# A change to a kernel

A Trainium2 kernel in raw Bass. Each change is traced through the code before it is run; then its result is given, and at the end why.

## The inputs

From the reference program:

~~~python
kernel_name = 'mk_seq_postln_d1_jaxref_r4_a786d5'
_drawn_inputs = setup_inputs
def setup_inputs(seed: int=0):
    np.random.seed(seed)
    _w = jnp.asarray
    def _L0_attn_setup():
        import jax, jax.numpy as jnp
        import numpy as np
        B, N, E, H = (2, 512, 256, 16)
        D = E // H
        LN_EPS = 1e-05
        key = jax.random.key(seed)
        k1, k2 = jax.random.split(key)
        x = jax.random.normal(k1, (B, N, E), dtype=jnp.float32)
        gamma = jnp.ones((E,), dtype=jnp.float32)
        beta = jnp.zeros((E,), dtype=jnp.float32)
        w_qkv = jax.random.normal(k2, (3 * E, E), dtype=jnp.float32) * E ** (-0.5)
        return {'x': x, 'gamma': gamma, 'beta': beta, 'w_qkv': w_qkv}
    _L0_attn_in = _L0_attn_setup()
    def _L0_ffn_setup():
        import jax, jax.numpy as jnp
        import numpy as np
        D_IN, D_HID = (256, 1024)
        def _ternary(key, shape):
            return jax.random.randint(key, shape, -1, 2).astype(jnp.float32)
        def _tlin(x, w, s):
            return jnp.einsum('bsi,oi->bso', x, w) * s
        key = jax.random.key(seed)
        ks = jax.random.split(key, 12)
        inv = lambda fan: 1.0 / np.sqrt(fan).astype(np.float32)
        return {'x': jax.random.normal(ks[0], (4, 512, D_IN), dtype=jnp.float32), 'w1_w': _ternary(ks[1], (D_HID, D_IN)), 'w1_s': jax.random.uniform(ks[2], (D_HID,), dtype=jnp.float32) * inv(D_IN), 'w2_w': _ternary(ks[3], (D_HID, D_IN)), 'w2_s': jax.random.uniform(ks[4], (D_HID,), dtype=jnp.float32) * inv(D_IN), 'h1_w': _ternary(ks[5], (D_HID, D_HID)), 'h1_s': jax.random.uniform(ks[6], (D_HID,), dtype=jnp.float32) * inv(D_HID), 'h2_w': _ternary(ks[7], (D_HID, D_HID)), 'h2_s': jax.random.uniform(ks[8], (D_HID,), dtype=jnp.float32) * inv(D_HID), 'w3_w': _ternary(ks[9], (D_IN, D_HID)), 'w3_s': jax.random.uniform(ks[10], (D_IN,), dtype=jnp.float32) * inv(D_HID)}
    _L0_ffn_in = _L0_ffn_setup()
    _d = {'L0_attn_x': _L0_attn_in['x'], 'L0_attn_gamma': _L0_attn_in['gamma'], 'L0_attn_beta': _L0_attn_in['beta'], 'L0_attn_w_qkv': _L0_attn_in['w_qkv'], 'L0_ffn_w1_w': _L0_ffn_in['w1_w'], 'L0_ffn_w1_s': _L0_ffn_in['w1_s'], 'L0_ffn_w2_w': _L0_ffn_in['w2_w'], 'L0_ffn_w2_s': _L0_ffn_in['w2_s'], 'L0_ffn_h1_w': _L0_ffn_in['h1_w'], 'L0_ffn_h1_s': _L0_ffn_in['h1_s'], 'L0_ffn_h2_w': _L0_ffn_in['h2_w'], 'L0_ffn_h2_s': _L0_ffn_in['h2_s'], 'L0_ffn_w3_w': _L0_ffn_in['w3_w'], 'L0_ffn_w3_s': _L0_ffn_in['w3_s']}
    _x0 = _d['L0_attn_x']
    _d['L0_attn_x'] = jax.random.normal(jax.random.fold_in(jax.random.key(seed), 1), (1, 4096, 256), dtype=_x0.dtype)
    del _x0
    return _d
def setup_inputs(seed=0):
    import zlib
    import numpy as np
    out = dict(_drawn_inputs(seed))
    spreads = {'L0_attn_gamma': (1.0, 0.2), 'L0_attn_beta': (0.0, 0.1)}
    factors = {'L0_ffn_w1_w': 8.0,
     'L0_ffn_w1_s': 8.0,
     'L0_ffn_w2_w': 8.0,
     'L0_ffn_w2_s': 8.0,
     'L0_ffn_h1_w': 8.0,
     'L0_ffn_h1_s': 8.0,
     'L0_ffn_h2_w': 8.0,
     'L0_ffn_h2_s': 8.0,
     'L0_ffn_w3_w': 8.0,
     'L0_ffn_w3_s': 8.0}
    for name, (base, spread) in spreads.items():
        noise = np.random.default_rng([zlib.crc32(name.encode()), seed]).standard_normal(out[name].shape)
        drawn = base * np.exp(spread * noise) if base else spread * noise
        out[name] = jnp.asarray(drawn.astype(out[name].dtype))
    for name, factor in factors.items():
        out[name] = (out[name] * factor).astype(out[name].dtype)
    return out
~~~

## The kernel

This version passes the check below. Parts that the changes do not touch are left out, as marked.

~~~python
import concourse.bass as bass
from concourse import mybir
from contextlib import ExitStack
fp32 = mybir.dt.float32
fp32r = mybir.dt.float32r
bf16 = mybir.dt.bfloat16
int32 = mybir.dt.int32
ALU = mybir.AluOpType
ACT = mybir.ActivationFunctionType
AX = mybir.AxisListType
S, E, H, FF = 4096, 256, 16, 1024
D = E // H
P = 128
EC, FC = E // P, FF // P
QB = 512
NJ = S // QB
TI = QB // P
G, GH = 4, 4
GE = GH * D
LOW_BITS = 12
WC = 2048
EPS = 1e-5
MASK = -1e30
# ... lines 24 to 30 stand in the diff
    return TI * (j + 1)
TBASE = [sum(tiles_of(i) for i in range(j)) for j in range(NJ + 1)]
NT = TBASE[NJ]
def max_unit(j, n):
    h, rest = divmod(n, TI * (j + 1))
    i, c = divmod(rest, j + 1)
    return h, i, c, QB if c < j else P * (i + 1)
# ... lines 38 to 43 stand in the diff
        self.base = {J: sum(units_of(i) for i in maxima if i < J) for J in maxima}
        ahead = [(J, n) for J in maxima for n in range(units_of(J))]
        self.work, at = {}, 0
        for j in steps:
            for t in range(tiles_of(j)):
                self.work[j, t] = ([], [])
        for j in steps:
            T = tiles_of(j)
            goal = min(len(ahead), sum(1 for J, _ in ahead if J <= j + 1) + LEAD[j])
            first = NEXT_MAX_AT if j == NJ - 1 else 0
            begin, stop = at, T - STOP[j]
            for t in range(T):
                upto = begin + (goal - begin) * max(0, min(t + 1, stop) - first) // (stop - first)
                self.work[j, t][0].extend(ahead[at:upto])
                for J, n in ahead[at:upto]:
                    if n == units_of(J) - 1:
                        self.work[j, t][1].append(("max", J))
                if t == ACC_AT and j > 0:
                    self.work[j, t][1].append(("acc", j - 1))
                for J, where in preps.items():
                    if where == (j, t):
# ... lines 65 to 93 stand in the diff
        return self.prep_count(J) if self.steps else 1
    def max_count(self, J):
        return 1 + self.maxima.index(J)
ACC_AT = 1
LEAD = [21, 12, 8, 8, 14, 8, 0, GH * TI * 3]
STOP = [0, 0, 0, 0, 0, 0, 2, 0]
NEXT_MAX_AT = 19
WITHIN = {J: (J - 3, {3: 0, 4: 6, 5: 4, 6: 2, 7: 3}[J]) for J in range(3, NJ)}
START_ORDER = [("qk", NEXT), ("stat", 3), ("qk", NEXT + 1), ("norm", 3), ("qk", NEXT + 2), ("stat", 4), ("norm", 4),
               ("v", NEXT), ("stat", 5), ("norm", 5), ("v", NEXT + 1), ("stat", 6), ("norm", 6), ("v", NEXT + 2),
               ("stat", 7), ("norm", 7), ("max", NEXT), ("max", NEXT + 1)]
STAGED = 3
STAGING = slice(4 * QB, (4 + STAGED) * QB)
STAGED_HEADS = (1, 2)
START = Plan([], {NEXT: None, NEXT + 1: None, NEXT + 2: None}, [NEXT, NEXT + 1])
GROUP = Plan(range(NJ), {**WITHIN, NEXT: (NJ - 1, 4), NEXT + 1: (NJ - 1, 14), NEXT + 2: (NJ - 1, 22)},
             list(range(2, NEXT + 2)))
LAST = Plan(range(NJ), WITHIN, list(range(2, NJ)))
def block_kernel(nc, x, gamma, beta, wqkv, w1, s1, w2, s2, h1w, h1s, h2w, h2s, w3, s3, out):
    with ExitStack() as ctx:
        def sb(name, shape, dt=fp32):
            return ctx.enter_context(nc.sbuf_tensor(name, shape, dt))
# ... lines 116 to 118 left out
        QS = sb("QS", [P, NQ, GH, QB], fp32r)
        early = [QS[:, n, :, :].rearrange("p h q -> p (h q)").rearrange("p (c f) -> p c f", c=w.shape[0] // P)
                 for n, w in enumerate((w1, w2, w3))]
        early_load = [ctx.enter_context(nc.semaphore(f"early_load{n}")) for n in range(3)]
        low_bits = sb("low_bits", [1, 1], int32)
        banks = [ctx.enter_context(nc.psum_tensor(f"bank{i}", [P, 512], fp32)) for i in range(8)]
        with ExitStack() as own:
            def sba(name, shape, dt=fp32):
                return own.enter_context(nc.sbuf_tensor(name, shape, dt))
            xnT = sba("xnT", [P, EC, S])
            KS = sba("KS", [P, GH, S], fp32r)
            V = sba("V", [P, S // P, GH, VW])
            qscale = sba("qscale", [P, 1])
            mask = sba("mask", [P, P], bf16)
            ident16 = sba("ident16", [P, P], bf16)
            PR = sba("PR", [P, NPB, GH, QB])
            norm = Normaliser(nc, own, xres, ident, eps, xnT, PR, banks)
            norm.begin(nc, x, gamma, beta, V, qscale, mask, ident16)
            attend(nc, norm, PR, wqkv, xres, ident, xnT, KS, QS, V, qscale, mask, ident16, banks,
                   (w1, w2, h1w, h2w, w3), low_bits, tuple(zip(early, (w1, w2, w3), early_load)))
        inexact = nc.values_load(low_bits[0:1, 0:1], min_val=0, max_val=2 ** LOW_BITS - 1)
        with nc.If(inexact == 0):
            nc.all_engine_barrier()
            feed_forward_exact(nc, w1, s1, w2, s2, h1w, h1s, h2w, h2s, w3, s3, out, xres, ident, eps, banks,
                               QS, early, early_load)
        with nc.Else():
            nc.all_engine_barrier()
            feed_forward(nc, w1, s1, w2, s2, h1w, h1s, h2w, h2s, w3, s3, out, xres, ident, eps, banks)
def clear(nc, sems):
    for s in sems:
        nc.gpsimd.sem_clear(s)
# ... lines 150 to 156 stand in the diff
        def sb(name, shape, dt=fp32):
            return ctx.enter_context(nc.sbuf_tensor(name, shape, dt))
        self.xres, self.ident, self.eps, self.xnT, self.banks = xres, ident, eps, xnT, banks
        self.xn = PR[:, 0, :, :].rearrange("p h q -> p (h q)").rearrange("p (s i e) -> p s i e", s=2, i=TI)
        self.gb = sb("gb", [P, 2, EC])
        self.stats = sb("stats", [P, TI, 6])
        self.mv = sb("mv", [P, TI, 2])
        self.std = sb("std", [P, TI, 1])
        self.rstd = sb("rstd", [P, TI, 1])
        self.const_load = sem("const_load")
        self.x_load = [sem(f"x_load{c}") for c in range(NJ)]
        self.zeroed = sem("zeroed")
        self.consts = sem("consts")
# ... lines 170 to 175 left out
        self.xnt_ready = sem("xnt_ready")
        self.xnt_done = sem("xnt_done")
# ... lines 178 to 181 left out
        dve.wait_ge(self.stat_done, 2 * TI * c + TI)
        for i in range(TI):
            dve.bn_aggr(self.mv[:, i, :], self.stats[:, i, :]).then_inc(self.stat_done, 1)
    def scale(self, dve, c):
        dve.wait_ge(self.std_done, c + 1)
        dve.reciprocal(self.rstd[:, :, :], self.std[:, :, :]).then_inc(self.rstd_done, 1)
        dve.wait_ge(self.rstd_done, c + 1)
        if c >= 2:
            dve.wait_ge(self.xnt_ready, EC * (c - 1))
        for i in range(TI):
            dve.tensor_scalar(self.xn[:, c % 2, i, :], self.xres[:, TI * c + i, :], self.mv[:, i, 0:1],
                              self.rstd[:, i, :], ALU.subtract, ALU.mult).then_inc(self.xn_done, 1)
    def deviation(self, act, c):
# ... lines 195 to 206 stand in the diff
            last.then_inc(self.xnt_ready, 1)
    def copy(self, act, c):
        for f in range(EC):
            act.wait_ge(self.xnt_ready, EC * c + f + 1)
            act.activation(self.xnT[:, f, QB * c:QB * (c + 1)], self.bank(c, f)[:, :], ACT.Identity,
                           scale=self.gb[:, 0, f:f + 1], bias=self.gb[:, 1, f:f + 1]).then_inc(self.xnt_done, 1)
    def fill(self, pool, KS, QS, stacked, staging, staged_heads):
        pool.memset(QS[ROWS:P, :, :, :].bitcast(fp32), 0.0).then_inc(self.filled, 1)
        parts = [KS[ROWS:P, h:h + 1, :] for h in range(GH) if h not in staged_heads]
        parts += [KS[ROWS:P, h:h + 1, 0:staging.start] for h in staged_heads]
        parts += [KS[ROWS:P, h:h + 1, staging.stop:S] for h in staged_heads]
        for n, part in enumerate(parts):
            pool.wait_ge(self.filled, n + 1)
            pool.memset(part.bitcast(fp32), 1.0).then_inc(self.filled, 1)
        pool.wait_ge(stacked, 16 * 32)
        for n, h in enumerate(staged_heads):
            pool.wait_ge(self.filled, len(parts) + n + 1)
            pool.memset(KS[ROWS:P, h:h + 1, staging].bitcast(fp32), 1.0).then_inc(self.filled, 1)
    def begin(self, nc, x, gamma, beta, V, qscale, mask, ident16):
        ident, eps, zeroed, consts = self.ident, self.eps, self.zeroed, self.consts
        with ExitStack() as ctx:
            block = ctx.enter_context(nc.Block())
            @block.sync
            def _(sp):
                sp.dma_start(self.gb[:, 0, :], gamma).then_inc(self.const_load, 16)
                sp.dma_start(self.gb[:, 1, :], beta).then_inc(self.const_load, 16)
                for c in range(NJ):
                    sp.dma_start(self.xres[:, TI * c:TI * (c + 1), :],
                                 x[0, QB * c:QB * (c + 1), :].rearrange("(t p) e -> p t e", p=P))\
                      .then_inc(self.x_load[c], 16)
            @block.gpsimd
            def _(pool):
                pool.memset(ident[:, :], 0.0).then_inc(zeroed, 1)
                pool.memset(mask[:, :], 0.0).then_inc(zeroed, 1)
# ... lines 241 to 245 left out
                pool.affine_select(out=mask[:, :], in_=mask[:, :], compare_op=ALU.is_ge, fill=MASK, base=0,
# ... lines 247 to 262 left out
            def _(dve):
# ... lines 264 to 267 left out
                dve.tensor_copy(ident16[:, :], ident[:, :]).then_inc(self.cast_done, 1)
# ... lines 269 to 273 left out
def attend(nc, norm, PR, wqkv, xres, ident, xnT, KS, QS, V, qscale, mask, ident16, banks, ff_weights, low_bits, early):
    with ExitStack() as ctx:
        sems = []
        def sem(name):
            sems.append(ctx.enter_context(nc.semaphore(name)))
            return sems[-1]
        def sb(name, shape, dt=fp32):
            return ctx.enter_context(nc.sbuf_tensor(name, shape, dt))
        wg = sb("wg", [P, EC, 3 * GE])
        qk_hi = sb("qk_hi", [P, QB], fp32r)
        qk_lo = sb("qk_lo", [P, QB], fp32r)
        acc_sb = sb("acc_sb", [P, QB])
        pm = sb("pm", [P, GH * TI, NJ])
        rowmax = sb("rowmax", [P, GH * TI])
        mneg = sb("mneg", [P, 2, GH * TI], fp32r)
        mrow = sb("mrow", [2 * GH * TI, P], fp32r)
        recip = sb("recip", [P, TI, GH, 1])
        attn = sb("attn", [P, TI, GH, D])
        low_row = sb("low_row", [1, P])
        low_part = sb("low_part", [P, 1])
# ... lines 294 to 300 stand in the diff
        lo_done = sem("lo_done")
        stacked = sem("stacked")
        v_ready = sem("v_ready")
        v_done = sem("v_done")
        mx_ready = sem("mx_ready")
        mx_done = sem("mx_done")
        rowmax_done = sem("rowmax_done")
        mneg_hi = sem("mneg_hi")
        mneg_done = sem("mneg_done")
        mt_ready = sem("mt_ready")
        mrow_done = sem("mrow_done")
        max_stacked = sem("max_stacked")
        st_ready = sem("st_ready")
        exp_done = sem("exp_done")
        av_done = sem("av_done")
        acc_done = sem("acc_done")
        at_ready = sem("at_ready")
        recip_done = sem("recip_done")
        attn_done = sem("attn_done")
        res_done = sem("res_done")
        first_chunk = sem("first_chunk")
        chunk_load = [sem(f"chunk_load{i}") for i in range(2)]
        or_done = sem("or_done")
# ... lines 324 to 334 stand in the diff
        def hi_part(plan, J):
            return staged(plan, J, STAGED_HEADS[0], qk_hi)
        def lo_part(plan, J):
            return staged(plan, J, STAGED_HEADS[1], qk_lo)
        def ring_bank(plan, *use):
            return RING[plan.bank[use]]
        def tile_count(j, t):
            return TBASE[j] + t + 1
        def weight_chunks():
            for w in ff_weights:
                r = WC // w.shape[1]
                for at in range(0, w.shape[0], P * r):
                    yield w[at:at + P * r, :].rearrange("(p r) f -> p (r f)", r=r).bitcast(int32)
        n_chunks = len(list(weight_chunks()))
        def program(g, plan):
            block = ctx_g.enter_context(nc.Block())
            @block.sync
            def _(sp):
                def load_weights():
                    if NJ - 1 in plan.preps:
                        sp.wait_ge(v_ready, plan.prep_count(NJ - 1))
                    sp.dma_start(wg[:, :, :], wqkv[bass.ds(g + 1, 1), :, :].rearrange("o p (c f) -> p (o c) f", c=EC))\
                      .then_inc(wg_load, 16)
                def stack(j, part, rows_q, rows_k, count=1):
                    for r in rows_q:
                        for h in range(GH):
                            sp.dma_start(QS[r * D:(r + 1) * D, j % NQ:j % NQ + count, h, :].bitcast(fp32),
                                         part[h * D:(h + 1) * D, :].bitcast(fp32)
                                         .rearrange("p (c q) -> p c q", c=count)).then_inc(stacked, 16)
                    for r in rows_k:
                        for h in range(GH):
                            sp.dma_start(KS[r * D:(r + 1) * D, h, QB * j:QB * (j + count)].bitcast(fp32),
                                         part[GE + h * D:GE + (h + 1) * D, :].bitcast(fp32)).then_inc(stacked, 16)
                def stack_block(J):
                    sp.wait_ge(hi_done, plan.prep_count(J))
                    stack(J % NJ, qk_hi, (0, 2), (0, 1))
                    sp.wait_ge(lo_done, plan.prep_count(J))
                    stack(J % NJ, qk_lo, (1, 3), (2, 3))
                def stack_max(J):
                    j = J % NJ
                    sp.wait_ge(mrow_done, plan.max_count(J))
                    for part in range(2):
                        sp.dma_start(QS[MROW + part:MROW + part + 1, j % NQ, :, :].bitcast(fp32),
                                     mrow[part * GH * TI:(part + 1) * GH * TI, :].bitcast(fp32)).then_inc(max_stacked, 16)
                if not plan.steps:
                    load_weights()
                    sp.wait_ge(hi_done, STAGED)
                    stack(0, KS[:, STAGED_HEADS[0], STAGING], (0, 2), (0, 1), STAGED)
                    sp.wait_ge(lo_done, STAGED)
                    stack(0, KS[:, STAGED_HEADS[1], STAGING], (1, 3), (2, 3), STAGED)
                    for J in plan.maxima:
                        stack_max(J)
                for j in plan.steps:
                    for t in range(tiles_of(j)):
                        if (j, t) == (NJ - 3, 0) and NEXT in plan.preps:
                            load_weights()
                        for kind, J in plan.work[j, t][1]:
                            if kind == "qk":
                                stack_block(J)
                            if kind == "max":
                                stack_max(J)
                if plan is LAST:
                    sp.wait_ge(v_ready, plan.prep_count(NJ - 1))
                    for n, chunk in enumerate(weight_chunks()):
# ... lines 399 to 411 left out
            def _(pool):
                if not plan.steps:
                    norm.fill(pool, KS, QS, stacked, STAGING, STAGED_HEADS)
                if plan is LAST:
                    pool.wait_ge(st_ready, st_count(NJ - 1, 0, 0))
# ... lines 417 to 421 left out
            def _(act):
                def high_part(J):
                    count = plan.prep_count(J)
                    act.wait_ge(qk_ready, count)
                    if plan.steps and count > 1:
                        act.wait_ge(stacked, 16 * 32 * (count - 1))
                    act.activation(hi_part(plan, J), ring_bank(plan, "qk", J)[:, :], ACT.Copy, scale=qscale[:, :]).then_inc(hi_done, 1)
                def copy_v(J):
                    j, count = J % NJ, plan.prep_count(J)
                    act.wait_ge(v_ready, count)
                    act.activation(V[:, TI * j:TI * (j + 1), :, 0:D],
                                   ring_bank(plan, "v", J)[:, 0:TI * GE].rearrange("p (i h d) -> p i h d", i=TI, h=GH),
                                   ACT.Copy).then_inc(v_done, 1)
                def copy_max(J):
                    count = plan.max_count(J)
                    act.wait_ge(mt_ready, count)
                    if count > 1:
                        act.wait_ge(max_stacked, 32 * (count - 1))
                    act.activation(mrow[:, :], ring_bank(plan, "max", J)[0:2 * GH * TI, 0:P], ACT.Copy).then_inc(mrow_done, 1)
                def copy_acc(j):
# ... lines 442 to 444 left out
                    act.activation(acc_sb[:, :], ACC[:, :], ACT.Copy).then_inc(acc_done, 1)
                if not plan.steps:
                    for kind, J in START_ORDER:
                        if kind == "stat":
                            norm.deviation(act, J)
                        if kind == "norm":
                            norm.copy(act, J)
                        if kind == "qk":
                            high_part(J)
                        if kind == "v":
                            copy_v(J)
                        if kind == "max":
                            copy_max(J)
                for j in plan.steps:
                    for t in range(tiles_of(j)):
                        off = max(0, P * (t - TI * j))
                        for h in range(GH):
# ... lines 462 to 468 stand in the diff
                        for kind, J in plan.work[j, t][1]:
                            if kind != "acc":
                                {"qk": high_part, "v": copy_v, "max": copy_max}[kind](J)
                if plan.steps:
                    copy_acc(NJ - 1)
            @block.vector
            def _(dve):
                def split(J):
                    count = plan.prep_count(J)
                    dve.wait_ge(hi_done, count)
                    if plan.steps and count > 1:
                        dve.wait_ge(stacked, 16 * 32 * (count - 1))
                    dve.scalar_tensor_tensor(out=lo_part(plan, J), in0=ring_bank(plan, "qk", J)[:, :], scalar=qscale[:, :],
                                             in1=hi_part(plan, J).bitcast(fp32), op0=ALU.mult, op1=ALU.subtract)\
                       .then_inc(lo_done, 1)
                def maximum(J, n):
                    h, i, c, width = max_unit(J % NJ, n)
                    v = plan.base[J] + n
                    dve.wait_ge(mx_ready, v + 1)
                    dve.reduce_max(pm[:, h * TI + i, c:c + 1], ring_bank(plan, "unit", J, n)[:, 0:width], AX.X)\
                       .then_inc(mx_done, 1)
                def row_maximum(J):
                    j, count = J % NJ, plan.max_count(J)
                    dve.wait_ge(mx_done, plan.base[J] + units_of(J))
                    dve.tensor_reduce(rowmax[:, :], pm[:, :, 0:j + 1], axis=AX.X, op=ALU.max).then_inc(rowmax_done, 1)
                    dve.wait_ge(rowmax_done, count)
                    if count > 1:
                        dve.wait_ge(mt_ready, count - 1)
                    dve.tensor_scalar(mneg[:, 0, :], rowmax[:, :], -1.0, None, ALU.mult).then_inc(mneg_hi, 1)
                    dve.wait_ge(mneg_hi, count)
# ... lines 499 to 501 left out
                def attention_out(j):
                    dve.wait_ge(at_ready, j + 1)
                    sums = ring_bank(plan, "acc", j)[:, :].rearrange("p (i h w) -> p i h w", i=TI, h=GH)
                    dve.reciprocal(recip[:, :, :, :], sums[:, :, :, D:D + 1]).then_inc(recip_done, 1)
                    dve.wait_ge(recip_done, j + 1)
                    dve.tensor_tensor(attn[:, :, :, :], sums[:, :, :, 0:D],
                                      recip[:, :, :, :].broadcast_to([P, TI, GH, D]), ALU.mult).then_inc(attn_done, 1)
# ... lines 509 to 528 left out
                if not plan.steps:
                    for kind, J in START_ORDER:
                        if kind == "stat":
                            norm.statistics(dve, J)
                        if kind == "norm":
                            norm.scale(dve, J)
                        if kind == "qk":
                            split(J)
                        if kind == "max":
                            for n in range(units_of(J)):
                                maximum(J, n)
                            row_maximum(J)
                for j in plan.steps:
                    for t in range(tiles_of(j)):
                        units, passes = plan.work[j, t]
                        for J, n in units:
                            maximum(J, n)
                            if n == units_of(J) - 1:
                                row_maximum(J)
                        for kind, J in passes:
                            if kind == "acc":
                                attention_out(J)
                            if kind == "qk":
                                split(J)
                if plan is LAST:
                    test_weights()
                if plan.steps:
                    attention_out(NJ - 1)
# ... lines 557 to 566 stand in the diff
                        pe.wait_ge(lo_done, plan.prep_count(j))
                    if kind == "v":
                        pe.wait_ge(v_done, plan.prep_count(j))
                    if kind == "max":
                        pe.wait_ge(mrow_done, plan.max_count(j))
                    if kind == "acc":
                        pe.wait_ge(attn_done, j + 1)
                def project_qk(J):
                    j = J % NJ
                    if J == NEXT:
                        pe.wait_ge(wg_load, 16)
                    ring_free("qk", J)
                    for c in range(EC):
                        last = pe.matmul(ring_bank(plan, "qk", J)[:, :], wg[:, c, 0:2 * GE], xnT[:, c, QB * j:QB * (j + 1)],
                                         start=(c == 0), stop=(c == EC - 1))
                    last.then_inc(qk_ready, 1)
                def project_v(J):
                    j = J % NJ
                    ring_free("v", J)
                    for i in range(TI):
                        at = QB * j + P * i
                        for c in range(EC):
                            last = pe.matmul(ring_bank(plan, "v", J)[:, GE * i:GE * (i + 1)], xnT[:, c, at:at + P],
                                             wg[:, c, 2 * GE:3 * GE], start=(c == 0), stop=(c == EC - 1))
                    last.then_inc(v_ready, 1)
                def maximum(J, n):
                    j = J % NJ
# ... lines 594 to 597 left out
                    ring_free("unit", J, n)
                    diagonal = c == j
                    bank = ring_bank(plan, "unit", J, n)
                    last = pe.matmul(bank[:, 0:width], QS[0:MROW, j % NQ, h, P * i:P * (i + 1)],
                                     KS[0:MROW, h, QB * c:QB * c + width], start=True, stop=not diagonal)
                    if diagonal:
                        last = pe.matmul(bank[:, width - P:width], ident16[:, :], mask[:, :],
                                         start=False, stop=True)
                    last.then_inc(mx_ready, 1)
                def transpose_max(J):
                    ring_free("max", J)
                    pe.wait_ge(mneg_done, plan.max_count(J))
                    pe.transpose(ring_bank(plan, "max", J)[0:2 * GH * TI, 0:P], mneg[:, :, :].rearrange("p a n -> p (a n)").bitcast(fp32),
                                 ident[:, :]).then_inc(mt_ready, 1)
                def score(j, t, h):
# ... lines 613 to 630 stand in the diff
                    off = max(0, P * (t - TI * j))
                    if t == 0:
                        if j >= 1:
                            pe.wait_ge(acc_done, j)
                        if j in plan.preps:
                            pe.wait_ge(v_done, plan.prep_count(j))
                    pe.wait_ge(exp_done, st_count(j, t, GH - 1))
                    for h in range(GH):
                        last = pe.matmul(ACC[VW * h:VW * (h + 1), off:QB], V[:, t, h, :], PR[:, t % NPB, h, off:QB],
                                         start=(t == 0), stop=(t == tiles_of(j) - 1))
                    last.then_inc(av_done, 1)
                def transpose_acc(j):
                    ring_free("acc", j)
                    pe.wait_ge(acc_done, j + 1)
                    for i in range(TI):
                        last = pe.transpose(ring_bank(plan, "acc", j)[:, P * i:P * (i + 1)], acc_sb[:, P * i:P * (i + 1)], ident[:, :])
                    last.then_inc(at_ready, 1)
                if not plan.steps:
                    for kind, J in START_ORDER:
                        if kind == "norm":
                            norm.transpose(pe, J)
                        if kind == "qk":
                            project_qk(J)
                        if kind == "v":
                            project_v(J)
                        if kind == "max":
                            if J == NEXT:
                                pe.wait_ge(norm.filled, 1 + GH + len(STAGED_HEADS))
                            for n in range(units_of(J)):
                                maximum(J, n)
                            transpose_max(J)
                last_tile = None
                for j in plan.steps:
                    for t in range(tiles_of(j)):
# ... lines 665 to 671 stand in the diff
                        last_tile = j, t
                        for kind, J in passes:
                            {"qk": project_qk, "v": project_v, "max": transpose_max, "acc": transpose_acc}[kind](J)
                if plan.steps:
                    product(*last_tile)
                    transpose_acc(NJ - 1)
        with ExitStack() as ctx_g:
            program(-1, START)
        clear(nc, sems)
        with nc.Fori(0, G - 1) as g:
            with ExitStack() as ctx_g:
                program(g, GROUP)
            clear(nc, sems)
        with ExitStack() as ctx_g:
            program(G - 1, LAST)
def feed_forward_exact(nc, w1, s1, w2, s2, h1w, h1s, h2w, h2s, w3, s3, out, xres, ident, eps, banks,
                       QS, early, early_load):
    with ExitStack() as ctx:
        sems = []
        def sem(name, kept=False):
            s = ctx.enter_context(nc.semaphore("e_" + name))
            if not kept:
                sems.append(s)
            return s
        def sb(name, shape, dt=fp32):
            return ctx.enter_context(nc.sbuf_tensor("e_" + name, shape, dt))
        NB = 4
        NR, NTMP = 6, 4
        RING, TB = banks[0:NR], banks[6:8]
# ... lines 701 to 709 left out
        hid = sb("hid", [P, 2, 2, FC, QB], fp32r)
        tmp = sb("tmp", [P, NTMP, QB])
# ... lines 712 to 744 left out
        def unit(T, n):
            return UNITS * T + n
        def program(b):
            block = ctx_b.enter_context(nc.Block())
            @block.sync
            def _(sp):
                for v, s in enumerate((s1, s2, h1s, h2s)):
# ... lines 752 to 763 left out
            def _(act):
# ... lines 765 to 770 left out
                def copy_x1T(T):
                    for f in range(EC):
                        act.wait_ge(x1t_ready, EC * T + f + 1)
                        act.activation(x1T[:, 0, f, :], TB[f][:, :], ACT.Copy).then_inc(x1t_hi, 1)
                def gated_hi(T, o):
                    act.wait_ge(glu_done, FC * T + o + 1)
                    act.activation(hid[:, T % 2, 0, o, :], tmp[:, unit(T, o) % NTMP, :], ACT.Copy).then_inc(hi_done, 1)
# ... lines 778 to 783 left out
                for T in range(NB):
                    for o in range(FC):
                        act.wait_ge(glu_ready, FC * T + o + 1)
                        tmp_free(unit(T, o))
                        act.activation(tmp[:, unit(T, o) % NTMP, :], RING[2 * (o % 3)][:, :], ACT.Silu,
# ... lines 789 to 792 left out
                    for n in range(2 * FC):
                        u = unit(T, FC + n)
                        act.wait_ge(hid_ready, 2 * FC * T + n + 1)
                        tmp_free(u)
                        act.activation(tmp[:, u % NTMP, :], RING[(4 + n) % NR][:, :], ACT.Gelu,
# ... lines 798 to 807 left out
            def _(dve):
# ... lines 809 to 830 left out
                def x1T_low(T):
                    for f in range(EC):
                        dve.wait_ge(x1t_hi, EC * T + f + 1)
# ... lines 834 to 839 left out
                def y_read(T):
                    if T > 0:
                        dve.wait_ge(stored, 16 * T)
                    for i in range(TI):
                        dve.wait_ge(y_ready, TI * T + i + 1)
                        dve.tensor_tensor(y[:, i, :], RING[2 + i][:, 0:E], s3_sb[:, :], ALU.mult).then_inc(y_done, 1)
# ... lines 846 to 856 left out
                def y_normalise(T):
# ... lines 858 to 860 left out
                    for i in range(TI):
                        last = dve.tensor_scalar(y[:, i, :], y[:, i, :], ymv[:, i, 0:1], yrstd[:, i, :],
                                                 ALU.subtract, ALU.mult)
                    last.then_inc(o_done, 1)
                def y_last():
                    T = NB - 1
                    dve.wait_ge(stored, 16 * T)
                    for i in range(TI):
                        dve.wait_ge(y_ready, TI * T + i + 1)
                        dve.tensor_tensor(y[:, i, :], RING[2 + i][:, 0:E], s3_sb[:, :], ALU.mult).then_inc(y_done, 1)
# ... lines 871 to 881 left out
                for T in range(NB):
                    if T > 0:
                        y_read(T - 1)
                    for o in range(FC):
                        u = unit(T, o)
                        dve.wait_ge(silu_done, FC * T + o + 1)
                        dve.scalar_tensor_tensor(out=tmp[:, u % NTMP, :], in0=RING[2 * (o % 3) + 1][:, :],
# ... lines 889 to 892 left out
                    low_part(unit(T, FC - 1), T % 2, FC - 1)
                    if T > 0:
                        y_statistics(T - 1)
                    for n in range(2 * FC):
                        u = unit(T, FC + n)
# ... lines 898 to 912 left out
            def _(pe):
                def transpose_x1(T):
                    pe.wait_ge(x1_done, TI * (T + 1))
                    for f in range(EC):
                        for i in range(TI):
                            last = pe.transpose(TB[f][:, P * i:P * (i + 1)], y[:, i, P * f:P * (f + 1)], ident[:, :])
                        last.then_inc(x1t_ready, 1)
# ... lines 920 to 922 left out
                for T in range(NB):
                    for o in range(FC):
# ... lines 925 to 928 left out
                        for w, at in ((w1_sb, 0), (w2_sb, 1)):
                            for c in range(EC):
                                if o == 0 and at == 0:
                                    pe.wait_ge(x1t_lo, EC * T + c + 1)
                                for part in range(2):
                                    last = pe.matmul(RING[2 * (o % 3) + at][:, :], w[:, c, P * o:P * (o + 1)],
                                                     x1T[:, part, c, :], start=(c == 0 and part == 0),
                                                     stop=(c == EC - 1 and part == 1))
                        last.then_inc(glu_ready, 1)
                    for n in range(2 * FC):
# ... lines 939 to 946 left out
                        for c in range(FC):
                            if o == 0:
                                pe.wait_ge(parts_done, unit(T, FC * layer) + c + 1)
                            for part in range(2):
                                last = pe.matmul(RING[(4 + n) % NR][:, :], w[:, c, P * o:P * (o + 1)],
                                                 hid[:, (T + layer) % 2, part, c, :], start=(c == 0 and part == 0),
                                                 stop=(c == FC - 1 and part == 1))
                        last.then_inc(hid_ready, 1)
# ... lines 955 to 957 left out
                    order = [(i, c) for c in range(FC) for i in range(TI)]
                    if T == NB - 1:
                        order = sorted(order)
                    for i, c in order:
                        if i == 0:
                            pe.wait_ge(parts_done, unit(T, 2 * FC) + c + 1)
                        for part in range(2):
                            last = pe.matmul(RING[2 + i][:, 0:E], hid[:, T % 2, part, c, P * i:P * (i + 1)],
                                             w3_sb[:, c, :], start=(c == 0 and part == 0),
                                             stop=(c == FC - 1 and part == 1))
                        if c == FC - 1:
                            last.then_inc(y_ready, 1)
        out_v = out.rearrange("o (b t p) e -> b p (o t) e", p=P, t=TI)
        with nc.Fori(0, NJ // NB) as b:
# ... lines 972 to 974 left out
def feed_forward(nc, w1, s1, w2, s2, h1w, h1s, h2w, h2s, w3, s3, out, xres, ident, eps, banks):
    with ExitStack() as ctx:
        sems = []
        def sem(name, kept=False):
            s = ctx.enter_context(nc.semaphore(name))
            if not kept:
                sems.append(s)
            return s
        def sb(name, shape, dt=fp32):
            return ctx.enter_context(nc.sbuf_tensor(name, shape, dt))
        NB = 1
        w1_sb = sb("w1_sb", [P, EC, FF])
        w2_sb = sb("w2_sb", [P, EC, FF])
# ... lines 988 to 993 left out
        x1T = sb("x1T", [P, NB, EC, QB])
        hid = sb("hid", [P, 2, FC, QB])
        gate = sb("gate", [P, 2, QB])
# ... lines 997 to 1006 left out
        NR = 6
        RING, TB = banks[0:NR], banks[6:8]
# ... lines 1009 to 1029 left out
        def program(b):
# ... lines 1031 to 1039 left out
            def _(act):
                def copy_x1T(T):
                    for f in range(EC):
                        act.wait_ge(x1t_ready, EC * T + f + 1)
# ... lines 1044 to 1052 left out
                for T in range(NB):
                    for o in range(FC):
# ... lines 1055 to 1058 left out
                        act.activation(gate[:, n % 2, :], RING[2 * (o % 3)][:, :], ACT.Silu,
# ... lines 1060 to 1064 left out
                    for layer in range(2):
                        for o in range(FC):
                            n = FC * layer + o
                            act.wait_ge(hid_ready, 2 * FC * T + n + 1)
                            act.activation(hid[:, (layer + 1) % 2, o, :], RING[(4 + n) % NR][:, :], ACT.Gelu,
# ... lines 1070 to 1074 left out
            def _(dve):
# ... lines 1076 to 1089 left out
                def gated(T):
                    for o in range(FC):
                        n = FC * T + o
                        dve.wait_ge(silu_done, n + 1)
                        dve.scalar_tensor_tensor(out=hid[:, 0, o, :], in0=RING[2 * (o % 3) + 1][:, :],
                                                 scalar=s_sb[:, 1, o:o + 1], in1=gate[:, n % 2, :],
                                                 op0=ALU.mult, op1=ALU.mult).then_inc(glu_done, 1)
                def residual(T):
                    for i in range(TI):
                        dve.wait_ge(y_ready, TI * T + i + 1)
                        dve.tensor_tensor(y[:, T, i, :], RING[2 + i][:, 0:E], s3_sb[:, :], ALU.mult).then_inc(y_done, 1)
# ... lines 1101 to 1109 left out
                def output(T):
# ... lines 1111 to 1113 left out
                    for i in range(TI):
                        last = dve.tensor_scalar(o_sb[:, T, i, :], y[:, T, i, :], ymv[:, i, 0:1], yrstd[:, i, :],
                                                 ALU.subtract, ALU.mult)
                    last.then_inc(o_done, 1)
# ... lines 1118 to 1127 left out
            def _(pe):
                def transpose_x1(T):
                    pe.wait_ge(x1_done, TI * (T + 1))
                    for f in range(EC):
                        for i in range(TI):
                            last = pe.transpose(TB[f][:, P * i:P * (i + 1)], x1[:, T, i, P * f:P * (f + 1)],
                                                ident[:, :])
                        last.then_inc(x1t_ready, 1)
                transpose_x1(0)
                for T in range(NB):
                    pe.wait_ge(x1t_done, EC * (T + 1))
                    for o in range(FC):
# ... lines 1140 to 1143 left out
                        for w, at in ((w1_sb, 0), (w2_sb, 1)):
                            for c in range(EC):
                                last = pe.matmul(RING[2 * (o % 3) + at][:, :], w[:, c, P * o:P * (o + 1)],
                                                 x1T[:, T, c, :], start=(c == 0), stop=(c == EC - 1))
                        last.then_inc(glu_ready, 1)
                    for layer in range(2):
                        w = (h1_sb, h2_sb)[layer]
                        for o in range(FC):
# ... lines 1152 to 1154 left out
                            for c in range(FC):
# ... lines 1156 to 1159 left out
                                last = pe.matmul(RING[(4 + n) % NR][:, :], w[:, c, P * o:P * (o + 1)],
                                                 hid[:, layer, c, :], start=(c == 0), stop=(c == FC - 1))
                            last.then_inc(hid_ready, 1)
                    if T < NB - 1:
                        transpose_x1(T + 1)
                    for i in range(TI):
                        for c in range(FC):
                            if i == 0:
                                pe.wait_ge(gelu_done, 2 * FC * T + FC + max(c, TI + 1) + 1)
                            last = pe.matmul(RING[2 + i][:, 0:E], hid[:, 0, c, P * i:P * (i + 1)], w3_sb[:, c, :],
                                             start=(c == 0), stop=(c == FC - 1))
                        last.then_inc(y_ready, 1)
        with ExitStack() as ctx_l:
            block = ctx_l.enter_context(nc.Block())
            @block.sync
            def _(sp):
                for v, s in enumerate((s1, s2, h1s, h2s)):
                    sp.dma_start(s_sb[:, v, :], s).then_inc(s_load, 16)
                sp.dma_start(s3_sb[:, :], s3.rearrange("(o e) -> o e", o=1).broadcast_to([P, E])).then_inc(s_load, 16)
                for n, (dst, src) in enumerate(((w1_sb, w1), (w2_sb, w2), (h1_sb, h1w), (h2_sb, h2w), (w3_sb, w3))):
# ... lines 1180 to 1184 left out
        with nc.Fori(0, NJ // NB) as b:
# ... lines 1186 to 1189 left out
def kernel(**inputs):
# ... lines 1191 to 1194 left out
    w = _np.asarray(inputs["L0_attn_w_qkv"]).reshape(3, G, GE, EC, P)
    wqkv = _np.ascontiguousarray(w.transpose(1, 4, 3, 0, 2).reshape(G, P, EC * 3 * GE))
# ... lines 1197 to 1209 left out
    for name, a in laid.items():
        a = _np.ascontiguousarray(a)
        arrays[f"in_{name}_dram"] = a
        args.append(nc.dram_tensor(f"in_{name}_dram", a.shape, _mybir.dt.from_np(a.dtype), kind="ExternalInput").ap())
    for i, (shape, dtype) in enumerate(_OUTS):
        args.append(nc.dram_tensor(f"out_{i}_dram", shape, _mybir.dt.from_np(_np.dtype(dtype)), kind="ExternalOutput").ap())
# ... lines 1216 to 1218 left out
~~~

## The check

Each version is built for the chip and then run in the instruction-level simulator with its race detector on. The run must end, and the outputs must be finite and agree with the reference within bounds. A version can fail by a data race, a semaphore race, a deadlock, NaN or inf, wrong values, a read of memory that it has not written, or a refusal by the build. The simulator fills memory that was never written with NaN and refuses most reads of bytes that still belong to an earlier tile.

## Change 1, to the kernel above

~~~diff
--- before.py
+++ after.py
@@ -24,7 +24,8 @@
 VW = 32
 ROWS = 4 * D
 MROW = P - 2
-NST, NRING, NPB = 3, 4, 2
+NORM_RING = 3
+NRING, NPB = 7, 2
 AV_AFTER = 2
 NQ = 4
 def tiles_of(j):
@@ -38,6 +39,8 @@
 NEXT = NJ
 def units_of(J):
     return GH * TI * (J % NJ + 1)
+def with_head(units, h):
+    return units[len(units) * h // GH:len(units) * (h + 1) // GH]
 class Plan:
     def __init__(self, steps, preps, maxima):
         self.steps, self.preps, self.maxima = steps, preps, maxima
@@ -65,29 +68,24 @@
                         self.work[j, t][1].append(("qk", J))
                         self.work[j, t + 1][1].append(("v", J))
                 at = upto
-        self.bank, self.former = {}, {}
-        users = [None] * NRING
-        def take(use, ring):
-            bank = ring[len(self.bank) % len(ring)]
-            self.bank[use], self.former[use] = bank, users[bank]
-            users[bank] = use
+        order = []
         if not steps:
             for kind, J in START_ORDER:
                 if kind == "max":
-                    for n in range(units_of(J)):
-                        take(("unit", J, n), range(NRING))
+                    order += [("unit", J, n) for n in range(units_of(J))]
                 if kind in ("qk", "v", "max"):
-                    take((kind, J), range(NRING))
+                    order.append((kind, J))
         for (j, t), (units, passes) in self.work.items():
-            ring = range(NRING) if j < NJ - 1 else range(1, NRING)
-            if (j, t) == (NJ - 1, 0):
-                self.former["scores"] = users[0]
-            for J, n in units:
-                take(("unit", J, n), ring)
-            for use in passes:
-                take(use, ring)
+            for h in range(GH):
+                order.append(("score", j, t, h))
+                order += [("unit", J, n) for J, n in with_head(units, h)]
+            order += passes
         if steps:
-            take(("acc", NJ - 1), range(1, NRING))
+            order.append(("acc", NJ - 1))
+        first = 0 if steps else NORM_RING
+        banks = NRING - first
+        self.bank = {use: first + n % banks for n, use in enumerate(order)}
+        self.former = dict(zip(order, [None] * banks + order))
     def prep_count(self, J):
         return 1 + list(self.preps).index(J)
     def stack_count(self, J):
@@ -150,7 +148,6 @@
     nc.all_engine_barrier()
 class Normaliser:
     FIRST = 3
-    RING = 3
     def __init__(self, nc, ctx, xres, ident, eps, xnT, PR, banks):
         def sem(name):
             return ctx.enter_context(nc.semaphore(name))
@@ -195,12 +192,12 @@
         act.wait_ge(self.stat_done, 2 * TI * (c + 1))
         act.activation(self.std[:, :, :], self.mv[:, :, 1:2], ACT.Sqrt, bias=self.eps[:, :]).then_inc(self.std_done, 1)
     def bank(self, c, f):
-        return self.banks[(EC * c + f) % self.RING]
+        return self.banks[(EC * c + f) % NORM_RING]
     def transpose(self, pe, c):
         pe.wait_ge(self.xn_done, TI * (c + 1))
         for f in range(EC):
-            if EC * c + f >= self.RING:
-                pe.wait_ge(self.xnt_done, EC * c + f - self.RING + 1)
+            if EC * c + f >= NORM_RING:
+                pe.wait_ge(self.xnt_done, EC * c + f - NORM_RING + 1)
             for i in range(TI):
                 last = pe.transpose(self.bank(c, f)[:, P * i:P * (i + 1)],
                                     self.xn[:, c % 2, i, P * f:P * (f + 1)], self.ident[:, :])
@@ -294,7 +291,7 @@
         low_max = sb("low_max", [P, 1], int32)
         chunks = [xnT[:, 0, WC * slot:WC * (slot + 1)].bitcast(int32) for slot in range(2)]
         ored = xnT[:, 1, 0:WC].bitcast(int32)
-        ST, RING, ACC = banks[0:NST], banks[NST:NST + NRING], banks[NST + NRING]
+        RING, ACC = banks[0:NRING], banks[NRING]
         wg_load = sem("wg_load")
         qk_ready = sem("qk_ready")
         hi_done = sem("hi_done")
@@ -324,11 +321,6 @@
         row_load = sem("row_load")
         def st_count(j, t, h):
             return GH * (TBASE[j] + t) + h + 1
-        before_last = GH * TBASE[NJ - 1]
-        ST_LAST = [ST[(before_last + s) % NST] for s in range(NST)] + [RING[0]]
-        def st_bank(j, t, h):
-            n = st_count(j, t, h) - 1
-            return ST_LAST[(n - before_last) % len(ST_LAST)] if j == NJ - 1 else ST[n % NST]
         def staged(plan, J, head, part):
             at = STAGING.start + QB * (J - NEXT)
             return part[:, :] if plan.steps else KS[:, head, at:at + QB]
@@ -462,7 +454,8 @@
                             act.wait_ge(st_ready, st_count(j, t, h))
                             if h == 0 and tile_count(j, t) > NPB:
                                 act.wait_ge(av_done, tile_count(j, t) - NPB)
-                            act.activation(PR[:, t % NPB, h, off:QB], st_bank(j, t, h)[:, off:QB], ACT.Exp)\
+                            act.activation(PR[:, t % NPB, h, off:QB], ring_bank(plan, "score", j, t, h)[:, off:QB],
+                                           ACT.Exp)\
                                .then_inc(exp_done, 1)
                         if t == 0 and j > 0:
                             copy_acc(j - 1)
@@ -557,10 +550,12 @@
             @block.tensor
             def _(pe):
                 def ring_free(*use):
-                    former = plan.former[use] if len(use) > 1 else plan.former[use[0]]
+                    former = plan.former[use]
                     if former is None:
                         return
                     kind, j = former[0:2]
+                    if kind == "score":
+                        pe.wait_ge(exp_done, st_count(*former[1:]))
                     if kind == "unit":
                         pe.wait_ge(mx_done, plan.base[j] + former[2] + 1)
                     if kind == "qk":
@@ -613,18 +608,13 @@
                     off = max(0, P * (t - TI * j))
                     if t == 0 and h == 0 and j in plan.maxima:
                         pe.wait_ge(max_stacked, 32 * plan.max_count(j))
-                    count = st_count(j, t, h)
-                    if count == before_last + NST + 1:
-                        ring_free("scores")
-                    elif count > before_last + NST:
-                        pe.wait_ge(exp_done, count - NST - 1)
-                    elif count > NST:
-                        pe.wait_ge(exp_done, count - NST)
+                    ring_free("score", j, t, h)
+                    bank = ring_bank(plan, "score", j, t, h)
                     diagonal = t >= TI * j
-                    last = pe.matmul(st_bank(j, t, h)[:, off:QB], KS[:, h, P * t:P * (t + 1)],
+                    last = pe.matmul(bank[:, off:QB], KS[:, h, P * t:P * (t + 1)],
                                      QS[:, j % NQ, h, off:QB], start=True, stop=not diagonal)
                     if diagonal:
-                        last = pe.matmul(st_bank(j, t, h)[:, off:off + P], mask[:, :], ident16[:, :],
+                        last = pe.matmul(bank[:, off:off + P], mask[:, :], ident16[:, :],
                                          start=False, stop=True)
                     last.then_inc(st_ready, 1)
                 def product(j, t):
@@ -665,7 +655,7 @@
                         units, passes = plan.work[j, t]
                         for h in range(GH):
                             score(j, t, h)
-                            for J, n in units[len(units) * h // GH:len(units) * (h + 1) // GH]:
+                            for J, n in with_head(units, h):
                                 maximum(J, n)
                             if h == AV_AFTER and last_tile:
                                 product(*last_tile)
~~~

### Trace

1. The hunks in order.
- Constants: `NST` goes, `NORM_RING = 3` comes, `NRING` goes from 4 to 7.
- `with_head` names the per-head slice of a tile's units.
- `Plan`: `take` is replaced by one list `order`; `bank` and `former` follow from positions in it.
- `Normaliser`: `self.RING` becomes `NORM_RING`.
- `attend`: `RING` is `banks[0:7]`, `ACC` is `banks[7]`; `before_last`, `ST_LAST` and `st_bank` go.
- ACT exp reads `ring_bank(plan, "score", j, t, h)`.
- `ring_free` gains a `score` case on `exp_done`.
- PE `score` calls `ring_free` in place of three count-based waits.
- The PE loop uses `with_head`.

2. Names and physical banks. Before, `ST` was banks 0 to 2, `RING` banks 3 to 6, `ACC = banks[NST + NRING]` bank 7. After, `ACC = banks[NRING]` is still bank 7. Does START now collide with the normaliser's transposes in banks 0 to 2? For START `first = 0 if steps else NORM_RING` gives 3, `banks = 4`, so its uses take `3 + n % 4`, banks 3 to 6 as before. The normaliser keeps `(EC * c + f) % NORM_RING`, banks 0 to 2. They stay disjoint. GROUP and LAST run no normaliser work, so banks 0 to 2 are free there; `clear(nc, sems)` with its `all_engine_barrier` lies between the programs.

3. Key shapes. `ring_bank(plan, *use)` looks up `plan.bank[use]`; `use` for a score is `("score", j, t, h)`, exactly what `order.append` stores. Keys are unique: a unit per (J, n), a pass per (kind, J), a score per (j, t, h). `former` pairs `order[n]` with `([None] * banks + order)[n]`, hence `order[n - banks]`, the previous user of the same bank. For `("score", j, t, h)`, `former[0:2]` is kind and j, and `st_count(*former[1:])` takes j, t, h. For a unit, `former[2]` is n. The dropped key `"scores"` has no remaining printed caller; neither has `st_bank` or `self.RING`. Left-out lines are not judged.

4. Does PE issue in the order of `order`? PE, per tile: `score(j, t, h)`, then `with_head(units, h)`, with `product` after head 2 (bank 7, outside the ring), then the passes; after all steps `transpose_acc(NJ - 1)`. `order` holds per tile score, units, four times, then `passes`, then `("acc", NJ - 1)`. The list is built after all passes have been appended, including `self.work[j, t + 1][1].append(("v", J))`. In START, PE takes all units of J, then `transpose_max`; `order` has units, then `("max", J)`. The orders agree.

5. Numbers by hand. GROUP, j=0, t=0: `goal` is 21, so `upto = 21 * 1 // 4 = 5` units; slices 0:1, 1:2, 2:3, 3:5. Positions: s0=0, u0=1, s1=2, u1=3, s2=4, u2=5, s3=6, u3=7, u4=8. u3 takes bank 0, former s0, wait `exp_done >= st_count(0,0,0) = 1`. u4 takes bank 1, former u0, wait `mx_done >= base + 1`. A unit can thus wait for the exp of its own tile's first score. ACT's exp at h=0 waits `av_done >= tile_count - 2`, product of two tiles earlier, which PE issued one tile earlier. It cannot wait on anything after u3.
A middle trip: j=4 has 102 units in 20 tiles, about 5 a tile plus 4 scores, so a ring distance of 7 usually reaches back within one tile. The last: j=7, t=31 of LAST, no units, so score (31,0) follows (29,1), `exp_done >= 4 * (112 + 29) + 2 = 566`. Final `acc` at n has former seven scores back, (30,1); its exp precedes `copy_acc(7)` on ACT.

6. Does each wait cover every reader of the bank? Score: one reader, exp on ACT, whose completion gives `exp_done`. Unit: one reader, `reduce_max`, `mx_done`. qk: ACT reads for hi, then DVE `split` waits `hi_done` and reads; the wait is on `lo_done`, so both are covered. v: `v_done`; max: `mrow_done`; acc: DVE reads `sums` for reciprocal and for `attn`, and waits `recip_done` between, so `attn_done` covers both. The increments are attached to the reading engine instructions; the Trainium skill says such updates fire on completion. A bank has one live user at a time, so the bank-collision rule on that skill's PSUM page is met too: no engine writes or reads a bank another still uses, apart from the ordered hi and lo reads.

7. A deadlock from coupling scores to DVE? A score may now wait for `mx_done`, `lo_done`, `attn_done`, `v_done` or `mrow_done`. Take score after `acc` of j-1, a pass of (j,1): it waits `attn_done >= j`. DVE `attention_out(j-1)` waits `at_ready`, given by `transpose_acc` already issued seven entries earlier; that waited `acc_done >= j`, from `copy_acc(j-1)` on ACT behind exps of (j,0), needing `av_done` of the last product, issued in (j,0) after head 2. All earlier in PE order.
For qk: `split` waits `hi_done`; ACT `high_part` waits `stacked` of the former block, from SP, which needs only earlier hi and lo counts. SP's `load_weights` at (5,0) needs the `v` of block 7, a pass of (4,4). Earlier again.

8. One consumer waits for a pass: `row_maximum` runs inside the unit loop and waits `mt_ready >= count - 1`. Could two blocks finish in one tile, so DVE waits for a transpose that PE reaches only after units stuck on DVE? The smallest maxima are 16 units (NEXT) and 32; at j=7 the 48 units spread over tiles 19 to 31, under 4 a tile, and in earlier steps about 5 a tile against at least 48 units a block. No tile completes two blocks, so the awaited transpose is in an earlier tile. In START, DVE finishes each block alone and PE transposes it before the next one's units. No cycle.

9. Did the removed waits order anything besides PSUM? `product` keeps `exp_done >= st_count(j, t, GH - 1)` before reading PR, and exp keeps `av_done` before overwriting PR. QS slot reuse rests on PE order up to `project_qk(J)` with `qk_ready`: block J is projected at step J-3, after step J-4 scores were issued; the TensorE page has matmuls start and end in program order. The `max_stacked` wait stays before the score. `acc_done` still guards ACC.

10. Accumulation and written bits. Score begins with `start=True` over `off:QB`, its mask matmul adds on `off:off + P`, and exp reads `off:QB`, so only written columns are read. Units read `0:width`, all written. v opens four groups in one bank one after another; each is complete before the next clear, and bits, not data, are cleared. The changed bank numbers alter none of this. Banks 0 to 2 have the same `[P, 512]` fp32 shape, legal for ACT and DVE reads.

11. Semaphores: no new increment. `exp_done` has ACT as its only incrementer, peaks at 4 * 144 = 576 as before, and is cleared behind the same barrier. The first seven uses per program have `former` None, after the barrier or block end.

12. Weighing: no fault was found. The riskiest new access is a unit or pass overwriting a bank a score just used, or a score overwriting a bank DVE reads; `pe.wait_ge(exp_done, st_count(*former[1:]))` and the kept kinds of `ring_free` close both, with `order` equal to PE's issue order. The forecast is a pass; residual doubt lies in left-out lines that might name a removed symbol.

Verdict before the run: it passes the check (chance of passing: 93 in 100).

### Result

The version passed the check.

## Why change 1 passed

A near version failed with a data race:

~~~text
PsumBankConflict: PSUM bank conflict (core 0): Activation READ(bank2) and the earlier PE WRITE(bank2) both use PSUM bank 2, partitions 0-31, and nothing orders them: the earlier instruction is PE instruction #102 and engine Activation is only synchronized with PE instructions through #90.
Prior Instruction I-631 :  PE Matmult out=[dt.float32@bank2_set+384:[[512, 128], [1, 128]]] in=[dt.bfloat16@mask_set:[[128, 128], [1, 128]], dt.bfloat16@ident16_set:[[128, 128], [1, 128]]] start_tensor_calc=False stop_tensor_calc=True tile_size=(128, 128) tile_position=(0, 0)  update:S[mx_ready]++1
[cut]
~~~

From that version to this one:

~~~diff
--- before.py
+++ after.py
@@ -25,4 +25,5 @@
 ROWS = 4 * D
 MROW = P - 2
+NORM_RING = 3
 NRING, NPB = 7, 2
 AV_AFTER = 2
@@ -82,6 +83,8 @@
         if steps:
             order.append(("acc", NJ - 1))
-        self.bank = {use: n % NRING for n, use in enumerate(order)}
-        self.former = dict(zip(order, [None] * NRING + order))
+        first = 0 if steps else NORM_RING
+        banks = NRING - first
+        self.bank = {use: first + n % banks for n, use in enumerate(order)}
+        self.former = dict(zip(order, [None] * banks + order))
     def prep_count(self, J):
         return 1 + list(self.preps).index(J)
@@ -146,5 +149,4 @@
 class Normaliser:
     FIRST = 3
-    RING = 3
     def __init__(self, nc, ctx, xres, ident, eps, xnT, PR, banks):
         def sem(name):
@@ -191,10 +193,10 @@
         act.activation(self.std[:, :, :], self.mv[:, :, 1:2], ACT.Sqrt, bias=self.eps[:, :]).then_inc(self.std_done, 1)
     def bank(self, c, f):
-        return self.banks[(EC * c + f) % self.RING]
+        return self.banks[(EC * c + f) % NORM_RING]
     def transpose(self, pe, c):
         pe.wait_ge(self.xn_done, TI * (c + 1))
         for f in range(EC):
-            if EC * c + f >= self.RING:
-                pe.wait_ge(self.xnt_done, EC * c + f - self.RING + 1)
+            if EC * c + f >= NORM_RING:
+                pe.wait_ge(self.xnt_done, EC * c + f - NORM_RING + 1)
             for i in range(TI):
                 last = pe.transpose(self.bank(c, f)[:, P * i:P * (i + 1)],
~~~

The place most easily broken is START, where the normaliser still transposes and ACT copies through `(EC * c + f) % NORM_RING`, banks 0 to 2, while the ring has grown to banks 0 to 6. `former` knows nothing of those users, so `ring_free` cannot guard them. `first = 0 if steps else NORM_RING` with `first + n % banks` keeps START's uses in banks 3 to 6.

The near version had `n % NRING`. START's six `qk` and `v` entries hold positions 0 to 5, so unit 3 stands at position 9, bank 2. Its mask matmul writes from column 512 - 128 = 384, which matches `bank2_set+384` and `mx_ready`. The reader is likely `norm.copy` of chunk 7, f = 0: (2 * 7 + 0) % 3 = 2, ordered only by `xnt_ready`. Counting 24 transposes for the chunks before `FIRST` (partly left out) and 66 later PE instructions, f = 0 ends at #90; the four transposes of f = 1 and two matmuls for each of units 0 to 3 bring the mask matmul of unit 3 to #102, as the message says.

The rule is the message's, and the Trainium skill's PSUM page agrees: different engines must be kept apart per bank and quadrant. In GROUP and LAST the full ring is guarded by `former`, since `order` follows PE's issue order and each wait names the bank's last reader.

On a chip. No chip run of this version is shown, and a pass in the simulator leaves that open.

The trace in hindsight. The forecast was right, and step 2 decided it by separating START's ring from the normaliser's banks.

Step 11 is false: "The first seven uses per program have `former` None". In START `banks` is 7 - 3 = 4, so the first four do.

Step 9 is false for two blocks: "block J is projected at step J-3". `NEXT` is projected at `NJ - 1`, step 7, which is J-1, and `NEXT + 1` there too, J-2. The slot order still holds.

Step 7 is false where it says that SP "needs only earlier hi and lo counts": SP also runs `stack_max`, which waits `mrow_done`, and the stacking of block 4 at (1,6) stands behind that of maximum 2 at (1,5). Those passes are earlier too, so no cycle follows.

Step 8's "under 4 a tile" holds only as the average, 48 / 13: nine of the tiles 19 to 31 take four units. No tile completes two blocks all the same.

Step 7's `av_done` wait inside `copy_acc` rests on left-out lines. The pass settles, for the simulator, the doubt about removed names in left-out lines and the deadlock questions of steps 7 and 8.

To carry over. When PSUM rings are merged, list every user of each bank in each program, including users that the new ring's bookkeeping does not record. Check that such users keep disjoint banks or have their own waits.
